# A change to a kernel

A Trainium2 kernel in raw Bass. Each change is traced through the code before it is run; then its result is given, and at the end why.

## The inputs

The reference program's inputs, by name, type and shape:

~~~text
x: float32 [2, 2048, 512]
ctx_1024: float32 [2, 154, 512]
itok_BxS2_4_31999: int32 [2, 154]
ctxb_2048x64: float32 [2, 154, 64]
mask_BxS2_ik0: int32 [2, 154]
L0_xattn_A: float32 [64, 64]
L0_xattn_Bmat: float32 [512, 64]
L0_xattn_Cmat: float32 [64, 512]
L0_xattn_W_in: float32 [512, 512]
L0_xattn_b_in: float32 [512]
L0_xattn_W_qkv: float32 [1536, 512]
L0_xattn_b_qkv: float32 [1536]
L0_xattn_W_o: float32 [512, 512]
L0_xattn_b_o: float32 [512]
L0_xattn_W_prog: float32 [512, 64]
L0_xattn_b_prog: float32 [512]
L0_xattn_g1: float32 [512]
L0_xattn_beta1: float32 [512]
L0_xattn_g2: float32 [512]
L0_xattn_beta2: float32 [512]
L1_xattn_Wq: float32 [512, 1024]
L1_xattn_bq: float32 [1024]
L1_xattn_Wk: float32 [512, 1024]
L1_xattn_bk: float32 [1024]
L1_xattn_Wv: float32 [512, 1024]
L1_xattn_bv: float32 [1024]
L1_xattn_Wo: float32 [1024, 512]
L1_xattn_bo: float32 [512]
L1_xattn_gamma: float32 [512]
L1_xattn_beta: float32 [512]
~~~

## The kernel

This version passes the check below. Parts that the changes do not touch are left out, as marked.

~~~python
from collections import Counter
from contextlib import ExitStack
import concourse.bass as bass
from concourse import mybir
F32 = mybir.dt.float32
F32R = mybir.dt.float32r
I32 = mybir.dt.int32
ALU = mybir.AluOpType
ACT = mybir.ActivationFunctionType
AX_X = mybir.AxisListType.X
P = 128
D = 512
KC = D // P
BATCH, SEQ = 2, 2048
TOKENS = BATCH * SEQ
BLOCK = 512
TILES = BLOCK // P
NBLK = TOKENS // BLOCK
BLK_PER_BATCH = SEQ // BLOCK
SLOTS = 2 * TILES
KEYS = 154
MAIN = P
REM = KEYS - MAIN
GAP = 32
CW = 2 * MAIN + 2 * GAP
# ... lines 26 to 29 left out
STATE = 64
# ... lines 31 to 34 left out
CHUNK = 16
CHUNKS = SEQ // CHUNK
ROUNDS = 2
SETTLED = 2.0 ** -18
def load_row(row):
    return row.rearrange("(a n) -> a n", a=1).broadcast_to([P, row.shape[0]])
# ... lines 41 to 63 left out
        for kind, (step, phase) in TAIL[layer].items():
# ... lines 65 to 68 left out
    for kind, at in HEAD[layer].items():
# ... lines 70 to 88 left out
ALSO = {"SS": ("T", "drained"), "XT": ("T",), "OT": ("T",), "YT": ("T",),
        "XL": ("split", "drained"), "OL": ("split", "drained"), "YL": ("split", "drained"),
# ... lines 91 to 93 left out
    for kind, rel, idx in items:
        n[kind] += 1
        n.update(ALSO.get(kind, ()))
        if kind in ("LD", "ST"):
            n[kind, TILES * ((par + rel) % 2) + idx] += 1
    return n
class Item:
    def __init__(self, kind, blk, par, idx, seen, per=None, trip=0):
        self.kind, self.blk, self.par, self.idx = kind, blk, par, idx
# ... lines 103 to 109 left out
    def batch(self):
        return self.blk // BLK_PER_BATCH
    @property
    def tile(self):
        return self.blk * TILES + self.idx
# ... lines 115 to 117 left out
def walk(eng, plan):
    base = Counter()
    def straight(some, n, par):
        for kind, rel, idx in some:
# ... lines 122 to 128 left out
    with eng.Fori(0, trips, 1) as i:
# ... lines 130 to 137 left out
    yield from straight(plan.items(last=True), NBLK - 1, (NBLK - 1) % 2)
    yield from straight(plan.end(), NBLK - 1, (NBLK - 1) % 2)
def after(eng, sem, value):
    if isinstance(value, int) and value <= 0:
        return
    eng.wait_ge(sem, value)
class Chain:
    def __init__(self, eng, sem):
        self.eng, self.sem, self.n = eng, sem, 0
    def then(self, ins):
        self.n += 1
        ins.then_inc(self.sem, 1)
        self.eng.wait_ge(self.sem, self.n)
def product(nc, out, stationary, moving, start, stop):
    (sh, sl), (mh, ml) = stationary, moving
    nc.tensor.matmul(out, sh, mh, start=start, stop=False)
    nc.tensor.matmul(out, sh, ml, start=False, stop=False)
    return nc.tensor.matmul(out, sl, mh, start=False, stop=stop)
def build(nc, a, y_dram):
    scratch = nc.dram_tensor("x1_dram", (TOKENS, D), F32, kind="Internal").ap()
    with ExitStack() as ctx:
        sb, sem = makers(nc, ctx)
        keep = dict(
            ident=sb("ident", [P, P], F32),
# ... lines 162 to 167 stand in the diff
            sb0, _ = makers(nc, c0)
            l0 = attention_tensors(sb0, "0", KC)
            l0 |= dict(
                wu=[sb0(f"wu_{x}", [P, KC, P], F32R) for x in ("high", "low")],
                ubias=sb0("ubias", [P, 1], F32),
                mod=sb0("mod", [P, BATCH, D], F32),
            )
# ... lines 175 to 181 stand in the diff
            l1 |= dict(
                mask=sb1("mask", [P, BATCH, 2, KEYS], F32),
                gamma=sb1("gamma", [P, D], F32),
                beta=sb1("beta", [P, D], F32),
            )
            with ExitStack() as cs:
                scan_and_prepare_layer1(nc, cs, sem, a, keep, l1)
            with ExitStack() as cw:
                run_layer(nc, cw, sem, 1, keep, l1, scratch, y_dram)
def makers(nc, ctx):
    sb = lambda name, shape, dt: ctx.enter_context(nc.sbuf_tensor(name, shape, dt))
    sem = lambda name: ctx.enter_context(nc.semaphore(name))
    return sb, sem
def attention_tensors(sb, tag, pairs):
    width = pairs * P
    return dict(
        pairs=pairs,
        wq=[sb(f"wq{tag}_{x}", [P, KC, width], F32R) for x in ("high", "low")],
        wo=[sb(f"wo{tag}_{x}", [P, pairs, D], F32R) for x in ("high", "low")],
        nbq=sb(f"nbq{tag}", [P, pairs], F32),
        kbd=sb(f"kbd{tag}", [P, BATCH, pairs, PAIRW], F32),
        vm=sb(f"vm{tag}", [P, BATCH, width], F32),
        vr=sb(f"vr{tag}", [P, BATCH, pairs, P], F32),
        bo=sb(f"bo{tag}", [P, D], F32),
    )
def evacuate_keys(nc, bank, l, u, bias):
    for e, (main, rem) in enumerate(((0, MAIN), (KEYS + REM, KEYS))):
        rows = slice(HD * e, HD * e + HD)
        nc.scalar.activation(l["kbd"][rows, :, u, main:main + MAIN],
                             bank[rows, 0:2 * MAIN].rearrange("p (b k) -> p b k", b=BATCH),
                             ACT.Identity, bias=bias[rows])
        last = nc.scalar.activation(l["kbd"][rows, :, u, rem:rem + REM],
                                    bank[rows, 2 * MAIN:CW].rearrange("p (b k) -> p b k", b=BATCH)[:, :, 0:REM],
                                    ACT.Identity, bias=bias[rows])
    return last
def evacuate_values(nc, bank, l, group, col):
    if group < BATCH:
        return nc.scalar.activation(l["vm"][:, group, col:col + D], bank[:], ACT.Copy)
    first = col // P
    for b in range(BATCH):
        for e in range(2):
            src = bank[GAP * b:GAP * b + REM, :].rearrange("p (u e d) -> p u e d", e=2, d=HD)[:, :, e, :]
            last = nc.scalar.activation(l["vr"][GAP * e:GAP * e + REM, b, first:first + D // P,
                                                HD * e:HD * e + HD], src, ACT.Copy)
    return last
def context_columns(group):
    return slice(group * MAIN, group * MAIN + (MAIN if group < BATCH else 2 * GAP))
def context_transposes(nc, bank, src, group, ident):
    w = MAIN if group < BATCH else 2 * GAP
    for k in range(KC):
        last = nc.tensor.transpose(bank[:, w * k:w * k + w], src[0:w, group, P * k:P * k + P], ident[0:w, 0:w])
    return last
def split_weight(nc, dve, l_pair, src, done):
    high, low = l_pair
    nc.vector.tensor_copy(high, src).then_inc(done[0], 1)
    done[1] += 1
    dve.wait_ge(done[0], done[1])
    nc.vector.tensor_tensor(low, src, high.bitcast(F32), ALU.subtract).then_inc(done[0], 1)
    done[1] += 1
def prepare_layer0(nc, ctx, sem, a, keep, l0):
# ... lines 242 to 248 stand in the diff
    vbo = sb("values_bias_through_wo", [P, D], F32)
    wb = sb("wb", [P, NQKV], F32)
    bqkv = sb("bqkv_col", [P, NQKV], F32)
    wbias = sb("wbias", [P, NQKV], F32)
    vb_wide = sb("vb_wide", [P, KC, P], F32)
    cx, cxn = sb("cx", [P, 3, D], F32), sb("cxn", [P, 3, D], F32)
# ... lines 255 to 261 stand in the diff
    pp, ppr = sb("pp", [P, BATCH, 64], F32), sb("pp_rem", [P, BATCH, 64], F32)
    wp, wpt = sb("wprog", [P, KC, 64], F32), sb("wprogT", [64, D], F32)
    bp = sb("bprog_row", [P, D], F32)
    ones = sb("ones", [P, P], F32)
    mean, mean_wide = sb("mean", [64, BATCH], F32), sb("mean_wide", [64, BATCH, P], F32)
    ctx_in, row_in, small_in, win_in = sem("p_ctx_in"), sem("p_row_in"), sem("p_small_in"), sem("p_win_in")
    w_in = [sem(f"p_w_in{i}") for i in range(4)]
    padded, zeroed, consts, pool_step = sem("p_padded"), sem("p_zeroed"), sem("p_consts"), sem("p_pool_step")
    ctx_stats, ctx_normed, dve_step, scaled = sem("p_ctx_stats"), sem("p_ctx_normed"), sem("p_dve_step"), sem("p_scaled")
    biases, filled, drained, split = sem("p_biases"), sem("p_filled"), sem("p_drained"), sem("p_split")
    mean_ready, vb_ready = sem("p_mean_ready"), sem("p_vb_ready")
    jobs = [("ctxT", g) for g in range(3)] + [("wT", r) for r in range(KC, NQKV)]
    jobs += [("keys", u) for u in range(KC)] + [("values", g) for g in range(3)]
    jobs += [("wT", r) for r in list(range(KC)) + list(range(NQKV, NQKV + KC))]
    jobs += [("aa", 0), ("wprogT", 0), ("mean", 0), ("wu", 0), ("ubias", 0), ("mod", 0), ("mod", 1), ("bo", 0)]
    after_job = {job: n + 1 for n, job in enumerate(jobs)}
    rows_order = list(range(KC, NQKV)) + list(range(KC))
    after_row = {r: n + 1 for n, r in enumerate(rows_order)}
    SMALL = 16 * 14
    block = ctx.enter_context(nc.Block())
    @block.sync
    def _(sp):
        sp.wait_ge(padded, 1)
        for b in range(BATCH):
            sp.dma_start(cx[:, b, :], a["ctx"][b, 0:MAIN, :]).then_inc(ctx_in, 16)
            sp.dma_start(cx[GAP * b:GAP * b + REM, 2, :], a["ctx"][b, MAIN:KEYS, :]).then_inc(ctx_in, 16)
        sp.dma_start(g1[:], load_row(a["g1"])).then_inc(row_in, 16)
        sp.dma_start(b1[:], load_row(a["beta1"])).then_inc(row_in, 16)
        wqkv = a["W_qkv"].rearrange("(m r p) n -> m p r n", p=P, r=KC)
        for m in (1, 2, 0):
            sp.dma_start(nat[:, KC * m:KC * m + KC, :], wqkv[m]).then_inc(w_in[m], 16)
        sp.dma_start(nat[:, NQKV:, :], a["W_o"].rearrange("(r p) n -> p r n", p=P)).then_inc(w_in[3], 16)
    @block.scalar
    def _(act):
        act.dma_start(bqkv[:], a["b_qkv"].rearrange("(c p) -> p c", p=P), allow_slow_non_contiguous=True).then_inc(small_in, 16)
        act.dma_start(g2[:], a["g2"].rearrange("(c p) -> p c", p=P), allow_slow_non_contiguous=True).then_inc(small_in, 16)
        act.dma_start(b2[:], a["beta2"].rearrange("(c p) -> p c", p=P), allow_slow_non_contiguous=True).then_inc(small_in, 16)
        act.dma_start(b_in[:], a["b_in"].rearrange("(c p) -> p c", p=P), allow_slow_non_contiguous=True).then_inc(small_in, 16)
        for e in range(2):
            act.dma_start(a2[:, STATE * e:STATE * (e + 1)], a["A"]).then_inc(small_in, 16)
            act.dma_start(keep["cc"][STATE * e:STATE * (e + 1), :], a["Cmat"]).then_inc(small_in, 16)
        act.dma_start(pp[:], a["pp"][:, 0:MAIN, :].rearrange("b p n -> p b n")).then_inc(small_in, 16)
        act.dma_start(wp[:], a["W_prog"].rearrange("(c p) n -> p c n", p=P)).then_inc(small_in, 16)
        act.dma_start(bp[:], load_row(a["b_prog"])).then_inc(small_in, 16)
        act.dma_start(l0["bo"][:], load_row(a["b_o"])).then_inc(small_in, 16)
# ... lines 307 to 313 stand in the diff
            if kind == "ctxT":
                cols = context_columns(i)
                w = cols.stop - cols.start
                last = nc.scalar.activation(ct[:, :, cols], x[:, 0:KC * w].rearrange("p (k c) -> p k c", k=KC), ACT.Copy)
            elif kind == "wT":
                m, r = divmod(i, KC)
                last = nc.scalar.activation(wt[:, m, :, P * r:P * r + P], x[:].rearrange("p (k c) -> p k c", k=KC), ACT.Copy)
            elif kind == "keys":
                if i == 0:
                    act.wait_ge(biases, 1)
                    act.wait_ge(zeroed, 2)
                last = evacuate_keys(nc, x, l0, i, wbias[:, KC + i:KC + i + 1])
            elif kind == "values":
                last = evacuate_values(nc, x, l0, i, 0)
            elif kind == "aa":
                last = nc.scalar.activation(keep["aa"][:], x[:, 0:STATE], ACT.Copy)
            elif kind == "wprogT":
                last = nc.scalar.activation(wpt[:], x[0:64, :], ACT.Copy)
            elif kind == "mean":
                last = nc.scalar.activation(mean[:], x[0:64, 0:BATCH], ACT.Copy, scale=1.0 / KEYS)
            elif kind == "wu":
                last = nc.scalar.activation(wur[:], x[:].rearrange("p (c n) -> p c n", c=KC), ACT.Copy)
            elif kind == "ubias":
                last = nc.scalar.activation(l0["ubias"][:], x[:, 0:1], ACT.Copy)
            elif kind == "mod":
                last = nc.scalar.activation(l0["mod"][:, i, :], x[:], ACT.Copy)
            elif kind == "bo":
                last = nc.scalar.activation(vbo[:], x[:], ACT.Copy)
            last.then_inc(drained, 1)
    @block.gpsimd
    def _(pool):
        nc.gpsimd.memset(cx[0:2 * GAP, 2, :], 0.0).then_inc(padded, 1)
        nc.gpsimd.memset(bm[:], 0.0).then_inc(padded, 1)
        nc.gpsimd.memset(ppr[:], 0.0).then_inc(padded, 1)
        nc.gpsimd.memset(ident[:], 0.0).then_inc(pool_step, 1)
        nc.gpsimd.memset(half[:], -0.5).then_inc(pool_step, 1)
        pool.wait_ge(pool_step, 2)
        nc.gpsimd.affine_select(out=ident[:], in_=ident[:], compare_op=ALU.not_equal, fill=1.0, base=0,
                                pattern=[[-1, P]], channel_multiplier=1).then_inc(consts, 1)
        nc.gpsimd.memset(ones[:], 1.0).then_inc(consts, 1)
        nc.gpsimd.memset(l0["kbd"][:], 0.0).then_inc(zeroed, 1)
        nc.gpsimd.memset(l0["vr"][:], 0.0).then_inc(zeroed, 1)
# ... lines 356 to 358 left out
        for g in range(3):
            w = MAIN if g < BATCH else 2 * GAP
            nc.gpsimd.tensor_scalar(cxn[0:w, g, :], cx[0:w, g, :], mv[0:w, g, 0:1], rstd[0:w, g:g + 1],
                                    ALU.subtract, ALU.mult).then_inc(ctx_normed, 1)
        pool.wait_ge(ctx_normed, 3)
        nc.gpsimd.memset(keep["hu"][0:STATE, :, :], 0.0).then_inc(pool_step, 1)
        pool.wait_ge(pool_step, 4)
        nc.gpsimd.memset(keep["hu"][STATE:P, :, 0:1], 0.0)
    @block.vector
    def _(dve):
        step = Chain(dve, dve_step)
        step.then(nc.vector.memset(mv[:], 1.0))
        dve.wait_ge(ctx_in, 64)
        for g in range(3):
            w = MAIN if g < BATCH else 2 * GAP
            step.then(nc.vector.bn_stats(stats[0:w, g, :], cx[0:w, g, :]))
            step.then(nc.vector.bn_aggr(mv[0:w, g, :], stats[0:w, g, :]))
        nc.vector.tensor_scalar(mv[:, :, 1], mv[:, :, 1], EPS, None, ALU.add).then_inc(ctx_stats, 1)
        dve.wait_ge(row_in, 32)
        for r in rows_order:
# ... lines 379 to 382 left out
            nc.vector.tensor_tensor(nat[:, r, :], nat[:, r, :], g1[:], ALU.mult).then_inc(scaled, 1)
            if r == NQKV - 1:
                dve.wait_ge(small_in, SMALL)
                nc.vector.tensor_tensor(wbias[:, KC:], bqkv[:, KC:], wb[:, KC:], ALU.add).then_inc(biases, 1)
        step.then(nc.vector.tensor_tensor(wbias[:, 0:KC], bqkv[:, 0:KC], wb[:, 0:KC], ALU.add))
        nc.vector.tensor_scalar(l0["nbq"][:], wbias[:, 0:KC], -SCALE, None, ALU.mult)
        dve.wait_ge(consts, 2)
        dve.wait_ge(biases, 1)
        for k in range(KC):
            nc.vector.tensor_scalar(vb_wide[:, k, :], ones[:], wbias[:, 2 * KC + k:2 * KC + k + 1], None,
                                    ALU.mult).then_inc(vb_ready, 1)
        done = [split, 0]
        dve.wait_ge(drained, after_job["wT", KC - 1])
        split_weight(nc, dve, [w[:] for w in l0["wq"]], wt[:, 0], done)
        dve.wait_ge(drained, after_job["wT", NQKV + KC - 1])
        split_weight(nc, dve, [w[:] for w in l0["wo"]], wt[:, 3], done)
        dve.wait_ge(drained, after_job["mean", 0])
        for b in range(BATCH):
            nc.vector.tensor_scalar(mean_wide[:, b, :], ones[0:64, :], mean[:, b:b + 1], None,
                                    ALU.mult).then_inc(mean_ready, 1)
        dve.wait_ge(drained, after_job["wu", 0])
# ... lines 404 to 407 left out
        for b in range(BATCH):
            dve.wait_ge(drained, after_job["mod", b])
            nc.vector.tensor_tensor(l0["mod"][:, b, :], l0["mod"][:, b, :], bp[:], ALU.add)
        dve.wait_ge(drained, after_job["bo", 0])
        nc.vector.tensor_tensor(l0["bo"][:], l0["bo"][:], vbo[:], ALU.add)
    @block.tensor
    def _(pe):
        pe.wait_ge(consts, 2)
        for n, (kind, i) in enumerate(jobs):
            after(pe, drained, n - 7)
            x = bank[n % 8]
            if kind == "ctxT":
                pe.wait_ge(ctx_normed, i + 1)
                last = context_transposes(nc, x, cxn, i, ident)
            elif kind == "wT":
                if i < NQKV:
# ... lines 424 to 426 left out
                for k in range(KC):
                    last = nc.tensor.transpose(x[:, P * k:P * k + P], nat[:, i, P * k:P * k + P], ident[:])
            elif kind == "keys":
                if i == 0:
                    pe.wait_ge(drained, after_job["wT", 2 * KC - 1])
                for k in range(KC):
                    last = nc.tensor.matmul(x[:, 0:CW], wt[:, 1, k, P * i:P * i + P], ct[:, k, :],
                                            start=(k == 0), stop=(k == KC - 1))
            elif kind == "values":
                if i == 0:
                    pe.wait_ge(drained, after_job["wT", NQKV - 1])
                cols = context_columns(i)
                for k in range(KC):
                    last = nc.tensor.matmul(x[0:cols.stop - cols.start, :], ct[:, k, cols], wt[:, 2, k, :],
                                            start=(k == 0), stop=(k == KC - 1))
            elif kind == "aa":
                pe.wait_ge(small_in, SMALL)
                last = nc.tensor.transpose(x[:, 0:STATE], a2[:], ident[0:STATE, 0:STATE])
            elif kind == "wprogT":
                for k in range(KC):
                    last = nc.tensor.transpose(x[0:64, P * k:P * k + P], wp[:, k, :], ident[:])
            elif kind == "mean":
                for b in range(BATCH):
                    nc.tensor.matmul(x[0:64, b:b + 1], pp[:, b, :], ones[:, 0:1], start=True, stop=False)
                    last = nc.tensor.matmul(x[0:64, b:b + 1], ppr[:, b, :], ones[:, 0:1], start=False, stop=True)
            elif kind == "wu":
                pe.wait_ge(win_in, 16)
                for c in range(KC):
                    for k in range(KC):
                        last = nc.tensor.matmul(x[:, P * c:P * c + P], win[:, k, P * c:P * c + P], bm[:, k, :],
                                                start=(k == 0), stop=(k == KC - 1))
            elif kind == "ubias":
                pe.wait_ge(drained, after_job["wu", 0])
                for k in range(KC):
                    nc.tensor.matmul(x[:, 0:1], bm[:, k, :], b_in[:, k:k + 1], start=(k == 0), stop=False)
                    last = nc.tensor.matmul(x[:, 0:1], wur[:, k, :], b2[:, k:k + 1], start=False, stop=(k == KC - 1))
            elif kind == "mod":
                pe.wait_ge(mean_ready, i + 1)
                last = nc.tensor.matmul(x[:], mean_wide[:, i, :], wpt[:], start=True, stop=True)
            elif kind == "bo":
                pe.wait_ge(vb_ready, KC)
                for k in range(KC):
                    last = nc.tensor.matmul(x[:], vb_wide[:, k, :], wt[:, 3, k, :], start=(k == 0), stop=(k == KC - 1))
            last.then_inc(filled, 1)
def scan_and_prepare_layer1(nc, ctx, sem, a, keep, l1):
    sb, _ = makers(nc, ctx)
# ... lines 473 to 510 stand in the diff
        sp.dma_start(bv[:], a["bv"].rearrange("(c p) -> p c", p=P), allow_slow_non_contiguous=True).then_inc(small_in, 16)
# ... lines 512 to 521 stand in the diff
        nc.gpsimd.memset(ones[:], 1.0).then_inc(consts, 1)
        nc.gpsimd.memset(l1["kbd"][:], 0.0).then_inc(zeroed, 1)
        nc.gpsimd.memset(l1["vr"][:], 0.0).then_inc(zeroed, 1)
    @block.tensor
    def _(pe):
        def scan_step(t, s):
            for b in range(BATCH):
# ... lines 529 to 537 stand in the diff
        pe.wait_ge(flag_ready, 1)
        unsettled = pe.value_load(flag[0:1, 0:1], min_val=0, max_val=1)
        with pe.If(unsettled > 0):
# ... lines 541 to 574 stand in the diff
            for b in range(BATCH):
                act.wait_ge(z_ready, BATCH * s + b + 1)
# ... lines 577 to 597 stand in the diff
                last = nc.scalar.activation(ct[:, :, cols], x[:, 0:KC * w].rearrange("p (k c) -> p k c", k=KC), ACT.Copy)
            elif kind == "keys":
                if i == 0:
                    act.wait_ge(small_in, SMALL)
                    act.wait_ge(zeroed, 2)
# ... lines 603 to 621 stand in the diff
            nc.vector.tensor_scalar(l1["mask"][:, :, min(h, 1), dst:dst + n], mask_in[:, :, src:src + n], 0, MASKED,
                                    ALU.is_equal, ALU.mult)
        dve.wait_ge(h_ready, BATCH + BATCH * SCAN_STEPS)
        dve.wait_ge(ends_kept, 1)
        now = state[0:STATE, :, :, CHUNK - 1]
        step.then(nc.vector.tensor_tensor(diff[:], now, ends[:], ALU.subtract))
        step.then(nc.vector.tensor_tensor(diff[:], diff[:], diff[:], ALU.mult))
        step.then(nc.vector.tensor_tensor(ends[:], now, now, ALU.mult))
        step.then(nc.vector.tensor_reduce(limit[:], ends[:].rearrange("p b c -> p (b c)"), AX_X, ALU.max))
        step.then(nc.vector.tensor_scalar(limit[:], limit[:], SETTLED * SETTLED, None, ALU.mult))
        step.then(nc.vector.tensor_scalar(diff[:], diff[:], limit[:], None, ALU.is_le))
        nc.vector.tensor_reduce(good[:], diff[:].rearrange("p b c -> p (b c)"), AX_X, ALU.add).then_inc(goods_ready, 1)
# ... lines 634 to 653 stand in the diff
    cat = [sb(name(f"catT_{x}"), [P, KC, P], F32R) for x in ("high", "low")]
    least = sb(name("least"), [P, 4, 2], F32)
    sums = sb(name("sums"), [P, 2, 2 * KC], F32)
    inv = sb(name("inv"), [P, 2 * KC], F32)
    fix = sb(name("ln_constants"), [P, 2, 2], F32)
    rstd = sb(name("rstd"), [P, 2, 2], F32)
    stats, mv = sb(name("stats"), [P, 2, 6], F32), sb(name("mv"), [P, 2, 2], F32)
    if layer == 0:
        xn = sb(name("xn"), [P, 2, D], F32)
        yn = sb(name("yn"), [P, D], F32)
        out = sb(name("out"), [P, 2, D], F32)
    else:
        hs = sb(name("scan_tile"), [P, TILES, P], F32)
        mask = sb(name("mask_now"), [P, 2, KEYS], F32)
    S, PT, O, T, G, W = keep["bank"][0:2], keep["bank"][2], keep["bank"][3], keep["bank"][4:6], keep["bank"][6], keep["bank"][7]
    slot_in = [sem(name(f"slot_in{i}")) for i in range(SLOTS)]
    slot_out = [sem(name(f"slot_out{i}")) for i in range(2 if layer == 0 else SLOTS)]
    s = {x: sem(name(x)) for x in (
        "pads", "tile_step", "tile_stats", "tile_rstd", "tile_normed", "bias_added", "hs_ready",
        "SS_filled", "XT_filled", "OT_filled", "YT_filled", "T_high", "T_drained", "G_filled", "G_drained", "scores_ready", "least_ready",
        "probs_ready", "pt_filled", "pt_drained", "pv_done", "inverses", "heads_ready", "cat_used",
        "W_drained", "out_step", "out_stats", "out_rstd", "out_normed", "out_pool", "out_ready", "mask_ready",
        "passed_dve", "passed_pool")}
    plan = Plan(*places(layer))
    rows = lambda it: bass.ds(it.tile * P, P)
    hu_flat = hu[:].rearrange("p b s -> p (b s)")
    hu_cols = lambda it: bass.ds(it.tile * P + it.batch + 1, P)
    kbd = l["kbd"][:].rearrange("p b u c -> p (b u c)")
    vm = l["vm"][:].rearrange("p b c -> p (b c)")
    vr = l["vr"][:].rearrange("p b u c -> p (b u c)")
    block = ctx.enter_context(nc.Block())
    @block.sync
    def _(sp):
        for it in walk(sp, plan):
            if it.kind == "LD":
                if layer == 0:
                    after(sp, s["out_ready"], it.done("RN"))
# ... lines 691 to 696 stand in the diff
                    sp.dma_start(dst_dram[rows(it), :], out[:, it.idx % 2, :]).then_inc(slot_out[it.idx % 2], 16)
                else:
                    sp.dma_start(dst_dram[rows(it), :], ring[:, it.slot, :]).then_inc(slot_out[it.slot], 16)
        for i in range(len(slot_out)):
            sp.wait_ge(slot_out[i], 16 * (NBLK * TILES // len(slot_out)))
    @block.tensor
    def _(pe):
        def transposes(it, chunk):
            after(pe, s["T_drained"], it.done("T") - 1)
            for k in range(KC):
                last = nc.tensor.transpose(T[it.side("T")][:, P * k:P * k + P], chunk(k), ident[:])
            last.then_inc(s[it.kind + "_filled"], 1)
        for it in walk(pe, plan):
            if it.kind == "SS":
                pe.wait_ge(s["hs_ready"], it.done("SS") + 1)
                after(pe, s["T_drained"], it.done("T") - 1)
                nc.tensor.matmul(T[it.side("T")][:], hs[:, it.idx, :], cc[:], start=True, stop=True).then_inc(
                    s["SS_filled"], 1)
            elif it.kind == "XT":
                if layer == 0:
                    pe.wait_ge(s["tile_normed"], it.done("XT") + 1)
                    transposes(it, lambda k: xn[:, it.idx % 2, P * k:P * k + P])
                else:
                    pe.wait_ge(s["T_drained"], it.done("drained"))
                    transposes(it, lambda k: ring[:, it.slot, P * k:P * k + P])
            elif it.kind == "Q":
                if it.idx == 0:
                    pe.wait_ge(s["T_drained"], it.done("drained"))
                after(pe, s["G_drained"], it.done("G"))
                for k in range(KC):
                    last = product(nc, G[:], [w[:, k, P * it.idx:P * it.idx + P] for w in l["wq"]],
                                   [x[:, k, :] for x in xt], start=(k == 0), stop=(k == KC - 1))
                last.then_inc(s["G_filled"], 1)
            elif it.kind == "S":
                t, u = divmod(it.idx, U)
                if it.idx < U:
                    pe.wait_ge(s["G_drained"], it.done("G"))
                after(pe, s["probs_ready"], it.done("S") - 1)
                nc.tensor.matmul(S[it.idx % 2][:, 0:PAIRW], qt[it.par][:, u, P * t:P * t + P],
                                 kbd[:, bass.ds(it.batch * (U * PAIRW) + u * PAIRW, PAIRW)],
                                 start=True, stop=True).then_inc(s["scores_ready"], 1)
            elif it.kind == "PT":
                pe.wait_ge(s["probs_ready"], it.done("PT") + 1)
                after(pe, s["pt_drained"], it.done("PT"))
                side = it.idx % 2
                for n, col in enumerate((0, SECOND + REM, MAIN)):
                    last = nc.tensor.transpose(PT[:, P * n:P * n + P], probs[:, side, col:col + P], ident[:])
                last.then_inc(s["pt_filled"], 1)
            elif it.kind == "PV":
                u, side = it.idx % U, it.idx % 2
                first, col = it.idx % KC == 0, P * (it.idx % KC)
                pe.wait_ge(s["pt_drained"], it.done("PV") + 1)
                if first:
                    after(pe, s["heads_ready"], it.done("ON"))
                nc.tensor.matmul(O[:, col:col + P], pt[:, side, 2 * P:3 * P],
                                 vr[:, bass.ds(it.batch * (U * P) + u * P, P)], start=first, stop=False)
                for h in range(2):
                    last = nc.tensor.matmul(O[:, col + HD * h:col + HD * h + HD], pt[:, side, P * h:P * h + P],
                                            vm[:, bass.ds(it.batch * (U * P) + u * P + HD * h, HD)],
# ... lines 756 to 760 left out
            elif it.kind == "WO":
                part = it.idx % 2 if layer else 0
                pe.wait_ge(s["T_drained"], it.done("drained"))
                if part == 0:
                    tile = it.done("WO") if layer == 0 else it.blk * TILES + it.idx // 2
                    after(pe, s["W_drained"], tile)
# ... lines 767 to 773 left out
            elif it.kind == "U":
                pe.wait_ge(s["T_drained"], it.done("drained"))
                after(pe, s["G_drained"], it.done("G"))
# ... lines 777 to 781 left out
    def _(act):
        bank_T = [t[:].rearrange("p (k c) -> p k c", k=KC) for t in T]
        act.wait_ge(s["pads"], 4)
        for it in walk(act, plan):
            if it.kind in ("XT", "OT", "YT"):
# ... lines 787 to 793 left out
                nc.scalar.activation(dst, bank_T[it.side("T")], ACT.Copy).then_inc(s["T_high"], 1)
# ... lines 795 to 798 left out
            elif it.kind == "U":
                act.wait_ge(s["cat_used"], it.done("cat_read") + 1)
                nc.scalar.activation(hu_flat[STATE:P, hu_cols(it)], G[STATE:P, 0:P], ACT.Identity,
                                     bias=l["ubias"][STATE:P]).then_inc(s["G_drained"], 1)
# ... lines 803 to 813 left out
    def _(dve):
        bank_T = [t[:].rearrange("p (k c) -> p k c", k=KC) for t in T]
        def statistics(which, x, step, count, ready):
            nc.vector.bn_stats(stats[:, which, :], x).then_inc(step, 1)
            dve.wait_ge(step, count + 1)
            dve.sem_inc(s["passed_dve"], 1)
            nc.vector.bn_aggr(mv[:, which, :], stats[:, which, :]).then_inc(ready, 1)
        for it in walk(dve, plan):
# ... lines 822 to 825 left out
            elif it.kind == "SS":
                dve.wait_ge(slot_in[it.slot], 16 * it.done(("LD", it.slot)))
                dve.wait_ge(s["SS_filled"], it.done("SS") + 1)
                nc.vector.tensor_tensor(ring[:, it.slot, :], T[it.side("T")][:], ring[:, it.slot, :], ALU.add).then_inc(s["T_drained"], 1)
            elif it.kind in ("XL", "OL", "YL"):
                dve.wait_ge(s["T_high"], it.done("split") + 1)
                high, low = ([x[:, :, P * it.idx:P * it.idx + P] for x in xt] if it.kind == "XL" else [x[:] for x in cat])
                nc.vector.tensor_tensor(low, bank_T[it.side("drained")], high.bitcast(F32), ALU.subtract).then_inc(s["T_drained"], 1)
            elif it.kind == "S":
                if layer == 1 and it.idx == 0:
# ... lines 836 to 838 left out
                    dve.wait_ge(s["mask_ready"], it.blk + 1)
# ... lines 840 to 846 left out
                else:
                    for h in range(2):
                        cols = bank_S[:, KEYS * h:KEYS * h + KEYS]
# ... lines 850 to 856 left out
            elif it.kind == "ON":
# ... lines 858 to 860 left out
                nc.vector.tensor_tensor(heads[:].rearrange("p (h d) -> p h d", d=HD), O[:].rearrange("p (h d) -> p h d", d=HD),
                                        inv[:].unsqueeze(2).to_broadcast([P, 2 * KC, HD]), ALU.mult).then_inc(s["heads_ready"], 1)
            elif it.kind == "RD":
# ... lines 864 to 866 left out
                nc.vector.tensor_tensor(x, W[:], x, ALU.add).then_inc(s["W_drained"], 1)
# ... lines 868 to 873 left out
    def _(pool):
# ... lines 875 to 878 left out
        def normalised(which, out, x, step, count, done):
            nc.gpsimd.tensor_tensor(rstd[:, which, :], mv[:, which, :], fix[:, 0, :], ALU.add).then_inc(step, 1)
            pool.wait_ge(step, 4 * count + 1)
            nc.gpsimd.tensor_tensor(rstd[:, which, 1:2], rstd[:, which, 1:2], fix[:, 1, 1:2], ALU.pow).then_inc(step, 1)
            pool.wait_ge(step, 4 * count + 2)
            nc.gpsimd.tensor_tensor(rstd[:, which, 0:1], rstd[:, which, 0:1], rstd[:, which, 1:2], ALU.mult).then_inc(step, 1)
            pool.wait_ge(step, 4 * count + 3)
            nc.gpsimd.tensor_tensor(rstd[:, which, 0:1], rstd[:, which, 0:1], fix[:, 1, 0:1], ALU.mult).then_inc(step, 1)
            pool.wait_ge(step, 4 * count + 4)
# ... lines 888 to 890 left out
            nc.gpsimd.tensor_scalar(out, x, rstd[:, which, 1:2], rstd[:, which, 0:1], ALU.mult, ALU.add).then_inc(done, 1)
        for it in walk(pool, plan):
            if it.kind == "LN":
# ... lines 894 to 897 left out
                nc.gpsimd.tensor_tensor(x, x, l["bo"][:], ALU.add).then_inc(s["bias_added"], 1)
# ... lines 899 to 901 left out
            elif it.kind == "XT" and layer == 1:
                x = ring[:, it.slot, :]
                pool.wait_ge(s["XT_filled"], it.done("XT") + 1)
                nc.gpsimd.tensor_tensor(x, x, l["bo"][:], ALU.add).then_inc(s["bias_added"], 1)
            elif it.kind == "RN":
# ... lines 907 to 910 left out
                if layer == 0:
                    after(pool, slot_out[it.idx % 2], (2 * it.blk + it.idx // 2) * 16)
                    pool.sem_inc(s["passed_pool"], 1)
                    nc.gpsimd.tensor_tensor(out[:, it.idx % 2, :], x, l["mod"][:].rearrange("p b n -> p (b n)")[:, bass.ds(it.batch * D, D)],
                                            ALU.add).then_inc(s["out_ready"], 1)
                else:
                    nc.gpsimd.tensor_tensor(x, x, l["gamma"][:], ALU.mult).then_inc(s["out_pool"], 1)
                    pool.wait_ge(s["out_pool"], tile + 1)
                    nc.gpsimd.tensor_tensor(x, x, l["beta"][:], ALU.add).then_inc(s["out_ready"], 1)
# ... lines 920 to 945 left out
~~~

## The check

Each version is built for the chip and then run in the instruction-level simulator with its race detector on. The run must end, and the outputs must be finite and agree with the reference within bounds. A version can fail by a data race, a semaphore race, a deadlock, NaN or inf, wrong values, a read of memory that it has not written, or a refusal by the build. The simulator fills memory that was never written with NaN and refuses most reads of bytes that still belong to an earlier tile. The race detector takes semaphore waits and drains, with what follows from them, as order. Queue order serves between TensorE's matmuls and transposes, except in the row-tile case below; on another engine it does not order a compute instruction's write after an earlier compute instruction's read, whatever the distance. It also counts as data races, when nothing orders them, two engines on one PSUM bank and 32-partition quadrant, reads included; two matmuls from different row tiles of one tiling mode into one bank and quadrant; and two Pool instructions in which different Q7 cores both read or both write the same 16 partitions, the cores being counted from each operand's start partition. A wait on an engine's compute instruction covers its earlier compute instructions. Most reads of SBUF or PSUM bytes last written under another tensor's name are refused, padding included.

## Change 1, to the kernel above

~~~diff
--- before.py
+++ after.py
@@ -162,6 +162,8 @@
             hu=sb("hu", [P, BATCH, 1 + SEQ], F32),
             aa=sb("aa", [P, STATE], F32),
             cc=sb("cc", [P, D], F32),
+            room=sb("room", [P, 3, KC * 2 * D], F32),
+            room_in=sem("room_in"),
             bank=[ctx.enter_context(nc.psum_tensor(f"bank{i}", [P, 512], F32)) for i in range(8)],
         )
         with ExitStack() as c0:
@@ -175,7 +177,8 @@
             with ExitStack() as cp:
                 prepare_layer0(nc, cp, sem, a, keep, l0)
             with ExitStack() as cw:
-                run_layer(nc, cw, sem, 0, keep, l0, a["x"], scratch)
+                run_layer(nc, cw, sem, 0, keep, l0, a["x"], scratch,
+                          [a[w].rearrange("(k p) n -> p k n", p=P) for w in ("Wk", "Wv", "Wo")])
         with ExitStack() as c1:
             sb1, _ = makers(nc, c1)
             l1 = attention_tensors(sb1, "1", 2 * KC)
@@ -242,7 +245,7 @@
     sb, _ = makers(nc, ctx)
     bank, ident = keep["bank"], keep["ident"]
     NQKV = 3 * KC
-    nat = sb("nat", [P, NQKV + KC, D], F32)
+    nat = keep["room"][:, 0:2, :].rearrange("p a (r n) -> p (a r) n", n=D)
     g1, b1 = sb("g1_row", [P, D], F32), sb("beta1_row", [P, D], F32)
     wt = sb("wt", [P, 4, KC, D], F32)
     product_out = sb("product_out", [P, D], F32)
@@ -255,7 +258,7 @@
     ct = sb("cnT", [P, KC, CW], F32)
     stats, mv = sb("ctx_stats", [P, 3, 6], F32), sb("ctx_mv", [P, 3, 2], F32)
     half, rstd = sb("ctx_minus_half", [P, 3], F32), sb("ctx_rstd", [P, 3], F32)
-    win, bm = sb("win", [P, KC, D], F32), sb("bm", [P, KC, P], F32)
+    win, bm = keep["room"][:, 2, 0:KC * D].rearrange("p (k n) -> p k n", n=D), sb("bm", [P, KC, P], F32)
     wur, wug = sb("wu_raw", [P, KC, P], F32), sb("wu_scaled", [P, KC, P], F32)
     g2, b2, b_in = sb("g2_col", [P, KC], F32), sb("beta2_col", [P, KC], F32), sb("b_in_col", [P, KC], F32)
     a2 = sb("a2", [STATE, 2 * STATE], F32)
@@ -307,7 +310,7 @@
         act.wait_ge(padded, 3)
         act.dma_start(ppr[0:REM, :, :], a["pp"][:, MAIN:KEYS, :].rearrange("b p n -> p b n")).then_inc(small_in, 16)
         act.dma_start(bm[:, :, STATE:P], a["Bmat"].rearrange("(c p) n -> p c n", p=P)).then_inc(small_in, 16)
-        act.dma_start(win[:], a["W_in"].rearrange("(c p) n -> p c n", p=P)).then_inc(win_in, 16)
+        act.dma_start(win, a["W_in"].rearrange("(c p) n -> p c n", p=P)).then_inc(win_in, 16)
         for n, (kind, i) in enumerate(jobs):
             act.wait_ge(filled, n + 1)
             x = bank[n % 8]
@@ -473,38 +476,43 @@
     bank, ident, hu, aa = keep["bank"], keep["ident"], keep["hu"], keep["aa"]
     U = l1["pairs"]
     W = U * P
-    stq, stk, sto = sb("wq1_f", [P, KC, W], F32), sb("wk1_f", [P, KC, W], F32), sb("wo1_f", [P, U, D], F32)
+    room = keep["room"]
+    stk, stv = (room[:, i, :].rearrange("p (k n) -> p k n", n=W) for i in range(2))
+    sto = room[:, 2, :].rearrange("p (k n) -> p k n", n=D)
+    stq = sb("wq1_f", [P, KC, W], F32)
     cx, ct = sb("cx1", [P, 3, D], F32), sb("cT", [P, KC, CW], F32)
-    bk, bv, bv_wide = sb("bk_col", [P, U], F32), sb("bv_col", [P, U], F32), sb("bv_wide", [P, 4, P], F32)
-    vbo = sb("values_bias_through_wo1", [P, D], F32)
+    bk, bv = sb("bk_col", [P, U], F32), sb("bv_col", [P, U], F32)
     ones = sb("ones1", [P, P], F32)
     mask_in = sb("mask_int", [P, BATCH, KEYS], I32)
     ends = sb("ends", [STATE, BATCH, CHUNKS], F32)
     diff, limit, good = sb("diff", [STATE, BATCH, CHUNKS], F32), sb("limit", [STATE, 1], F32), sb("good", [STATE, 1], F32)
     flag = sb("unsettled", [1, 1], I32)
-    wq_in, wk_in, wo_in, small_in, wv_in = (sem(f"s_{x}_in") for x in ("wq", "wk", "wo", "small", "wv"))
+    wq_in, small_in, beta_in = (sem(f"s_{x}_in") for x in ("wq", "small", "beta"))
     padded, zeroed, consts, dve_step = sem("s_padded"), sem("s_zeroed"), sem("s_consts"), sem("s_dve_step")
     z_ready, h_ready, ends_kept = sem("s_z_ready"), sem("s_h_ready"), sem("s_ends_kept")
     goods_ready, goods_summed, flag_ready = sem("s_goods_ready"), sem("s_goods_summed"), sem("s_flag_ready")
-    split, filled, drained, wide_ready = sem("s_split"), sem("s_filled"), sem("s_drained"), sem("s_wide_ready")
-    wide_used = sem("s_wide_used")
+    split, filled, drained = sem("s_split"), sem("s_filled"), sem("s_drained")
     jobs = [("ctxT", g) for g in range(3)] + [("keys", u) for u in range(U)]
     jobs += [("values", (g, half)) for half in range(W // D) for g in range(3)] + [("bo", 0)]
     after_job = {job: n + 1 for n, job in enumerate(jobs)}
     SMALL = 16 * (4 + 7)
     SCAN_STEPS = ROUNDS * CHUNK
+    JOB_BANKS = 5
+    FIRST_JOB = 4
+    def jobs_after(step):
+        if step is None:
+            return range((SCAN_STEPS - FIRST_JOB + 1) // 2, len(jobs))
+        n, odd = divmod(step - FIRST_JOB, 2)
+        return [n] if n >= 0 and not odd and n < len(jobs) else []
     before = hu[:, :, 0:SEQ].rearrange("p b (c s) -> p b c s", s=CHUNK)
     state = hu[:, :, 1:1 + SEQ].rearrange("p b (c s) -> p b c s", s=CHUNK)
     block = ctx.enter_context(nc.Block())
     @block.sync
     def _(sp):
-        sp.dma_start(stq[:], a["Wq"].rearrange("(k p) n -> p k n", p=P)).then_inc(wq_in, 16)
-        sp.dma_start(sto[:], a["Wo"].rearrange("(k p) n -> p k n", p=P)).then_inc(wo_in, 16)
         sp.wait_ge(padded, 1)
         for b in range(BATCH):
             sp.dma_start(cx[:, b, :], a["ctx"][b, 0:MAIN, :]).then_inc(small_in, 16)
             sp.dma_start(cx[GAP * b:GAP * b + REM, 2, :], a["ctx"][b, MAIN:KEYS, :]).then_inc(small_in, 16)
-        sp.dma_start(stk[:], a["Wk"].rearrange("(k p) n -> p k n", p=P)).then_inc(wk_in, 16)
         for b in range(BATCH):
             sp.dma_start(mask_in[:, b, :], load_row(a["mask"][b])).then_inc(small_in, 16)
         sp.dma_start(bk[:], a["bk"].rearrange("(c p) -> p c", p=P), allow_slow_non_contiguous=True).then_inc(small_in, 16)
@@ -512,10 +520,9 @@
         sp.dma_start(l1["nbq"][:], a["bq"].rearrange("(c p) -> p c", p=P), allow_slow_non_contiguous=True).then_inc(small_in, 16)
         sp.dma_start(l1["bo"][:], load_row(a["bo"])).then_inc(small_in, 16)
         sp.dma_start(l1["gamma"][:], load_row(a["gamma"])).then_inc(small_in, 16)
-        sp.wait_ge(split, 2)
-        sp.dma_start(stq[:], a["Wv"].rearrange("(k p) n -> p k n", p=P)).then_inc(wv_in, 16)
-        sp.dma_start(l1["beta"][:], load_row(a["beta"])).then_inc(wv_in, 16)
-        sp.wait_ge(wv_in, 32)
+        sp.dma_start(stq[:], a["Wq"].rearrange("(k p) n -> p k n", p=P)).then_inc(wq_in, 16)
+        sp.dma_start(l1["beta"][:], load_row(a["beta"])).then_inc(beta_in, 16)
+        sp.wait_ge(beta_in, 16)
     @block.gpsimd
     def _(pool):
         nc.gpsimd.memset(cx[0:2 * GAP, 2, :], 0.0).then_inc(padded, 1)
@@ -529,9 +536,37 @@
                 pe.wait_ge(h_ready, BATCH * s + b + 1)
                 nc.tensor.matmul(bank[b][0:STATE, 0:CHUNKS], aa[:], before[:, b, :, bass.ds(t, 1)],
                                  start=True, stop=True).then_inc(z_ready, 1)
-        with pe.Fori(0, ROUNDS, 1) as r:
-            with pe.Fori(0, CHUNK, 1) as t:
-                scan_step(t, r * CHUNK + t)
+        def run_job(n):
+            kind, i = jobs[n]
+            after(pe, drained, n - (JOB_BANKS - 1))
+            x = bank[3 + n % JOB_BANKS]
+            if kind == "ctxT":
+                pe.wait_ge(small_in, SMALL)
+                last = context_transposes(nc, x, cx, i, ident)
+            elif kind == "keys":
+                if i == 0:
+                    pe.wait_ge(keep["room_in"], 16 * 3)
+                    pe.wait_ge(drained, after_job["ctxT", 2])
+                for k in range(KC):
+                    last = nc.tensor.matmul(x[:, 0:CW], stk[:, k, P * i:P * i + P], ct[:, k, :],
+                                            start=(k == 0), stop=(k == KC - 1))
+            elif kind == "values":
+                group, part = i
+                cols = context_columns(group)
+                for k in range(KC):
+                    last = nc.tensor.matmul(x[0:cols.stop - cols.start, :], ct[:, k, cols], stv[:, k, D * part:D * part + D],
+                                            start=(k == 0), stop=(k == KC - 1))
+            elif kind == "bo":
+                for k in range(U):
+                    last = nc.tensor.matmul(x[:], bv[:, k:k + 1].to_broadcast([P, P]), sto[:, k, :],
+                                            start=(k == 0), stop=(k == U - 1))
+            last.then_inc(filled, 1)
+        for step in range(SCAN_STEPS):
+            scan_step(step % CHUNK, step)
+            for n in jobs_after(step):
+                run_job(n)
+        for n in jobs_after(None):
+            run_job(n)
         pe.wait_ge(consts, 1)
         pe.wait_ge(goods_ready, 1)
         nc.tensor.matmul(bank[2][0:1, 0:1], good[:], ones[0:STATE, 0:1], start=True, stop=True).then_inc(goods_summed, 1)
@@ -541,34 +576,6 @@
             with pe.Fori(0, CHUNKS - ROUNDS, 1) as r:
                 with pe.Fori(0, CHUNK, 1) as t:
                     scan_step(t, r * CHUNK + t + SCAN_STEPS)
-        for n, (kind, i) in enumerate(jobs):
-            after(pe, drained, n - 7)
-            x = bank[n % 8]
-            if kind == "ctxT":
-                pe.wait_ge(small_in, SMALL)
-                last = context_transposes(nc, x, cx, i, ident)
-            elif kind == "keys":
-                if i == 0:
-                    pe.wait_ge(wk_in, 16)
-                    pe.wait_ge(drained, after_job["ctxT", 2])
-                for k in range(KC):
-                    last = nc.tensor.matmul(x[:, 0:CW], stk[:, k, P * i:P * i + P], ct[:, k, :],
-                                            start=(k == 0), stop=(k == KC - 1))
-            elif kind == "values":
-                group, part = i
-                if i == (0, 0):
-                    pe.wait_ge(wv_in, 32)
-                cols = context_columns(group)
-                for k in range(KC):
-                    last = nc.tensor.matmul(x[0:cols.stop - cols.start, :], ct[:, k, cols], stq[:, k, D * part:D * part + D],
-                                            start=(k == 0), stop=(k == KC - 1))
-            elif kind == "bo":
-                for k in range(U):
-                    pe.wait_ge(wide_ready, k + 1)
-                    last = nc.tensor.matmul(x[:], bv_wide[:, k % 4, :], sto[:, k, :], start=(k == 0), stop=(k == U - 1))
-                    if k < U - 1:
-                        last.then_inc(wide_used, 1)
-            last.then_inc(filled, 1)
     @block.scalar
     def _(act):
         def scan_step(t, s):
@@ -577,21 +584,10 @@
                 nc.scalar.activation(state[0:STATE, b, :, bass.ds(t, 1)], bank[b][0:STATE, 0:CHUNKS].unsqueeze(2),
                                      ACT.Silu).then_inc(h_ready, 1)
         act.sem_inc(h_ready, BATCH)
-        for r in range(ROUNDS):
-            with act.Fori(0, CHUNK - 1, 1) as t:
-                scan_step(t, t + r * CHUNK)
-            if r == ROUNDS - 1:
-                act.wait_ge(ends_kept, 1)
-            scan_step(CHUNK - 1, CHUNK - 1 + r * CHUNK)
-        act.wait_ge(flag_ready, 1)
-        unsettled = act.value_load(flag[0:1, 0:1], min_val=0, max_val=1)
-        with act.If(unsettled > 0):
-            with act.Fori(0, CHUNKS - ROUNDS, 1) as r:
-                with act.Fori(0, CHUNK, 1) as t:
-                    scan_step(t, r * CHUNK + t + SCAN_STEPS)
-        for n, (kind, i) in enumerate(jobs):
+        def empty_bank(n):
+            kind, i = jobs[n]
             act.wait_ge(filled, n + 1)
-            x = bank[n % 8]
+            x = bank[3 + n % JOB_BANKS]
             if kind == "ctxT":
                 cols = context_columns(i)
                 w = cols.stop - cols.start
@@ -603,19 +599,32 @@
                 last = evacuate_keys(nc, x, l1, i, bk[:, i:i + 1])
             elif kind == "values":
                 last = evacuate_values(nc, x, l1, i[0], D * i[1])
-            elif kind == "bo":
-                last = nc.scalar.activation(vbo[:], x[:], ACT.Copy)
             last.then_inc(drained, 1)
+        for step in range(SCAN_STEPS):
+            if step == SCAN_STEPS - 1:
+                act.wait_ge(ends_kept, 1)
+            scan_step(step % CHUNK, step)
+            for n in jobs_after(step - 1):
+                empty_bank(n)
+        for n in list(jobs_after(SCAN_STEPS - 1)) + list(jobs_after(None)):
+            if jobs[n][0] != "bo":
+                empty_bank(n)
+        act.wait_ge(flag_ready, 1)
+        unsettled = act.value_load(flag[0:1, 0:1], min_val=0, max_val=1)
+        with act.If(unsettled > 0):
+            with act.Fori(0, CHUNKS - ROUNDS, 1) as r:
+                with act.Fori(0, CHUNK, 1) as t:
+                    scan_step(t, r * CHUNK + t + SCAN_STEPS)
     @block.vector
     def _(dve):
         step = Chain(dve, dve_step)
         done = [split, 0]
+        dve.wait_ge(keep["room_in"], 16 * 3)
+        split_weight(nc, dve, [w[:] for w in l1["wo"]], sto, done)
+        dve.wait_ge(h_ready, BATCH + BATCH * (ROUNDS - 1) * CHUNK)
+        nc.vector.tensor_copy(ends[:], state[0:STATE, :, :, CHUNK - 1]).then_inc(ends_kept, 1)
         dve.wait_ge(wq_in, 16)
         split_weight(nc, dve, [w[:] for w in l1["wq"]], stq[:], done)
-        dve.wait_ge(h_ready, BATCH + BATCH * (ROUNDS - 1) * CHUNK)
-        nc.vector.tensor_copy(ends[:], state[0:STATE, :, :, CHUNK - 1]).then_inc(ends_kept, 1)
-        dve.wait_ge(wo_in, 16)
-        split_weight(nc, dve, [w[:] for w in l1["wo"]], sto[:], done)
         dve.wait_ge(small_in, SMALL)
         step.then(nc.vector.tensor_scalar(l1["nbq"][:], l1["nbq"][:], -SCALE, None, ALU.mult))
         for h, (dst, src, n) in enumerate(((0, 0, KEYS), (REM, 0, MAIN), (0, MAIN, REM))):
@@ -634,20 +643,20 @@
         dve.wait_ge(goods_summed, 1)
         nc.vector.tensor_scalar(flag[:], bank[2][0:1, 0:1], float(STATE * BATCH * CHUNKS) - 0.5, None,
                                 ALU.is_lt).then_inc(flag_ready, 1)
-        dve.wait_ge(consts, 1)
-        for k in range(U):
-            after(dve, wide_used, k - 3)
-            nc.vector.tensor_scalar(bv_wide[:, k % 4, :], ones[:], bv[:, k:k + 1], None, ALU.mult).then_inc(wide_ready, 1)
-        dve.wait_ge(drained, after_job["bo", 0])
-        nc.vector.tensor_tensor(l1["bo"][:], l1["bo"][:], vbo[:], ALU.add)
-def run_layer(nc, ctx, sem, layer, keep, l, src_dram, dst_dram):
+        dve.wait_ge(filled, after_job["bo", 0])
+        nc.vector.tensor_tensor(l1["bo"][:], l1["bo"][:], bank[3 + (after_job["bo", 0] - 1) % JOB_BANKS][:], ALU.add)
+def run_layer(nc, ctx, sem, layer, keep, l, src_dram, dst_dram, next_weights=()):
     sb, _ = makers(nc, ctx)
     name = lambda x: f"{x}_l{layer}"
     U = l["pairs"]
     hu, cc, ident = keep["hu"], keep["cc"], keep["ident"]
-    ring = sb(name("ring"), [P, SLOTS, D], F32)
+    if layer == 0:
+        ring = sb(name("ring"), [P, SLOTS, D], F32)
+        qt = [sb(name(f"qT{i}"), [P, U, BLOCK], F32) for i in range(2)]
+    else:
+        ring = keep["room"][:, 0, :].rearrange("p (s n) -> p s n", n=D)
+        qt = [keep["room"][:, 1 + i, :].rearrange("p (u n) -> p u n", n=BLOCK) for i in range(2)]
     xt = [sb(name(f"xT_{x}"), [P, KC, BLOCK], F32R) for x in ("high", "low")]
-    qt = [sb(name(f"qT{i}"), [P, U, BLOCK], F32) for i in range(2)]
     probs = sb(name("probs"), [P, 2, PW], F32)
     pt = sb(name("probsT"), [P, 2, 3 * P], F32)
     heads = sb(name("heads"), [P, D], F32)
@@ -691,6 +700,8 @@
                 else:
                     after(sp, slot_out[it.slot], 16 * it.done(("ST", it.slot)))
                 sp.dma_start(ring[:, it.slot, :], src_dram[rows(it), :]).then_inc(slot_in[it.slot], 16)
+                if next_weights and isinstance(it.blk, int) and it.blk == 1 and it.idx < 3:
+                    sp.dma_start(keep["room"][:, it.idx, :].rearrange("p (k n) -> p k n", n=next_weights[it.idx].shape[2]), next_weights[it.idx]).then_inc(keep["room_in"], 16)
             elif it.kind == "ST":
                 sp.wait_ge(s["out_ready"], it.done("ST") + 1)
                 if layer == 0:
~~~

### Trace

**Step 1. The hunks in order.**
- `keep`: new `room` [P, 3, 4096] F32 and new semaphore `room_in`.
- `build`: layer 0's `run_layer` gets three weight views, Wk, Wv, Wo.
- `prepare_layer0`: `nat` becomes a view of `room[:, 0:2]`, `win` a view of `room[:, 2]`. The DMA of `win` drops its `[:]`.
- Scan: `stk`, `stv`, `sto` become views of `room`. `bv_wide`, `vbo` and five semaphores go, and `beta_in` comes. JOB_BANKS = 5, FIRST_JOB = 4, `jobs_after`.
- Scan sync: the Wk, Wo and Wv loads go, and `wq_in` moves later.
- Scan PE and ACT: loops unrolled with jobs between steps, on banks 3 to 7.
- Scan DVE: order changed; the `bo` sum is read from PSUM.
- `run_layer`: layer 1's `ring` and `qt` lie in `room`; sync issues the three weight loads beside LD of block 1.

**Step 2. Shapes of the views.**
One row of `room` is 4·2·512 = 4096 elements. `nat` needs 16·512 = 8192, which is two rows; the strides of `a` and `r` (4096 and 8·512) merge. `win` needs 2048. With W = 1024, `stk` and `stv` are [P, 4, 1024]; `sto` is [P, 8, 512]. The loads reshape by `shape[2]`: 1024, 1024, 512, in the order 0, 1, 2, so Wk, Wv and Wo land where `stk`, `stv` and `sto` look. Layer 1's `ring` is 8·512 and each `qt` is 8·512. All fit exactly.

**Step 3. Does it fit SBUF?**
`keep` is 512 + 16392 + 256 + 2048 + 49152 = 68360 B.
Layer 1 tensors, taking PAIRW as 308 (its line is left out, but the key columns end at 180 + 128): 32768·2 + 32 + 19712 + 8192·2 + 2048 + 2464 + 4096 = 110272. The sum is 178632.
Scan adds 16384 + 6144 + 5120 + 64 + 512 + 1232 + 1024 + 1024 + 12 = 31516, giving 210148; padding adds roughly 100.
Layer 1's run adds `xt` 16384, `probs` about 2512, `pt` 3072, `heads` 2048, `cat` 4096, `hs` 2048, `mask` 1232 and about 256 small, giving about 210280.
The Trainium skill puts the usable space at about 208 KiB, 212992 B. Both peaks fit with about 2.7 KB left.
Layer 0: `l0` is 61076. Preparation adds about 75072, for 204508. Its run adds about 71.5 KB, for about 200.8 KB. Both fit.

**Step 4. Are the loads into `room` ordered with its earlier users?**
`nat` and `win` are used only in the preparation block. The loads are issued in the following block, whose start follows the earlier block's end. Layer 0's `ring` and `qt` keep their own tensors, so nothing in that run touches `room`. The readers are PE, `pe.wait_ge(keep["room_in"], 16 * 3)` before the first keys job, and DVE with the same wait before reading `sto`. Three DMAs share one semaphore, but the wait is for the full 48, so no partial mix can meet it. Values and `bo` jobs come later on PE than the keys wait. The bytes stay under the name `room`.

**Step 5. Are all three loads issued?**
The condition is `isinstance(it.blk, int) and it.blk == 1 and it.idx < 3`. Block 1's LD must come from a straight part. The printed code ends with block 7 straight, leaving seven blocks for a loop of static parity; loads carry `rel`, so a peeled block 0 would yield block 1's loads with an integer. The deciding lines of `walk` and the plan are left out. If they were inside the Fori, `room_in` would stay at 0 and the scan would hang. No printed line shows that.

**Step 6. Job schedule.**
Jobs: 3 + 8 + 6 + 1 = 18. `jobs_after(4)` = [0], `jobs_after(6)` = [1], `jobs_after(30)` = [13], `jobs_after(31)` = []; None gives range(14, 18). Every job appears once.
ACT empties job n after scan step 5 + 2n: job 0 at step 5, job 13 at step 31, then 14, 15, 16; `bo` is skipped. Steps −1 to 3 give a negative n and an empty list.

**Step 7. Can PE and ACT block each other?**
PE job n waits for `drained` ≥ n − 4. Job 5 (step 14) needs 1, given after ACT step 5. Job 13 (step 30) needs 9, given by job 8 at ACT step 21. Job 17 needs 13, from job 12 at step 29. Job 3 at PE step 10 needs `drained` 3, from job 2 at ACT step 9, whose z comes from PE step 9, already issued. ACT step 31 waits for `ends_kept`; DVE gives it after `room_in` and `h_ready` ≥ 34, reached at step 15. DVE's `wq_in` wait comes after that copy. No cycle appears.

**Step 8. PSUM banks.**
Scan uses banks 0 and 1, the goods sum bank 2, jobs 3 + n % 5. Job n reuses job n−5's bank after `drained` ≥ n−4, exactly its evacuation. `bo` is n = 17, bank 5. DVE reads 3 + 17 % 5 = 5 after `filled` ≥ 18. ACT's last three jobs use banks 7, 3 and 4, and the conditional scan uses 0 and 1. No collision pair remains.

**Step 9. Scan state.**
PE step s waits for `h_ready` ≥ 2s + b + 1; the initial 2 plus the earlier steps give just that. Of the unrolled steps, step 31 alone overwrites column 15 after `ends`, and ACT waits for `ends_kept` first. The conditional scan on ACT starts after `flag_ready`, by which time DVE has finished reading `now`; PE's also follows `flag_ready`.

**Step 10. Removed waits and counts.**
`small_in`: 4 context + 2 mask + bk, bv, nbq, bo, gamma = 11, equal to 4 + 7. `beta` has its own wait on sync. Without `bv_wide`, DVE needs no `consts`; PE keeps `pe.wait_ge(consts, 1)`. Is `bv` ready for PE? Job 0 waits for SMALL. DVE has waited for SMALL before adding to `l1["bo"]`.

**Step 11. The new operands.**
`bv[:, k:k+1].to_broadcast([P, P])` as stationary has dim 0 over partitions and a zero element step. The Trainium skill describes an operand as step and count pairs, which can hold this, and states no ban on a zero step. The product is the sum of bv·Wo on every row, as before. The DVE add has one PSUM and one SBUF input, which is legal.

**Step 12. Weighing.**
No certain fault is found. The riskiest new access is the read of `room` in the scan, closed by `wait_ge(keep["room_in"], 16 * 3)`. The residue is the hidden `walk` (possible hang), the narrow SBUF margin, and the broadcast stationary operand. The forecast is a pass.

Verdict before the run: it passes the check (chance of passing: 80 in 100).

### Result

The version passed the check.

## Why change 1 passed

A near version deadlocked:

~~~text
DeadlockException: Deadlock detected!
simulate(): machine quiescent with 47 timeline(s) still parked — deadlock:
  core 0 I-5521: parked on SemWait { wait: SyncWait { sync_type: semaphore, id: 183, ant_name: Some("s_wide_ready"), wait_mode: sem_ge_imm, wait_value: Some(1), wait_reg: None }, receive_overhead_ns: 29 }
  core 0 I-5792: parked on SemWait { wait: SyncWait { sync_type: semaphore, id: 179, ant_name: Some("s_flag_ready"), wait_mode: sem_ge_imm, wait_value: Some(1), wait_reg: None }, receive_overhead_ns: 4 }
[cut]
~~~

From that version to this one:

~~~diff
--- before.py
+++ after.py
@@ -482,5 +482,5 @@
     stq = sb("wq1_f", [P, KC, W], F32)
     cx, ct = sb("cx1", [P, 3, D], F32), sb("cT", [P, KC, CW], F32)
-    bk, bv, bv_wide = sb("bk_col", [P, U], F32), sb("bv_col", [P, U], F32), sb("bv_wide", [P, 4, P], F32)
+    bk, bv = sb("bk_col", [P, U], F32), sb("bv_col", [P, U], F32)
     ones = sb("ones1", [P, P], F32)
     mask_in = sb("mask_int", [P, BATCH, KEYS], I32)
@@ -492,6 +492,5 @@
     z_ready, h_ready, ends_kept = sem("s_z_ready"), sem("s_h_ready"), sem("s_ends_kept")
     goods_ready, goods_summed, flag_ready = sem("s_goods_ready"), sem("s_goods_summed"), sem("s_flag_ready")
-    split, filled, drained, wide_ready = sem("s_split"), sem("s_filled"), sem("s_drained"), sem("s_wide_ready")
-    wide_used = sem("s_wide_used")
+    split, filled, drained = sem("s_split"), sem("s_filled"), sem("s_drained")
     jobs = [("ctxT", g) for g in range(3)] + [("keys", u) for u in range(U)]
     jobs += [("values", (g, half)) for half in range(W // D) for g in range(3)] + [("bo", 0)]
@@ -560,8 +559,6 @@
             elif kind == "bo":
                 for k in range(U):
-                    pe.wait_ge(wide_ready, k + 1)
-                    last = nc.tensor.matmul(x[:], bv_wide[:, k % 4, :], sto[:, k, :], start=(k == 0), stop=(k == U - 1))
-                    if k < U - 1:
-                        last.then_inc(wide_used, 1)
+                    last = nc.tensor.matmul(x[:], bv[:, k:k + 1].to_broadcast([P, P]), sto[:, k, :],
+                                            start=(k == 0), stop=(k == U - 1))
             last.then_inc(filled, 1)
         for step in range(SCAN_STEPS):
@@ -647,8 +644,4 @@
         nc.vector.tensor_scalar(flag[:], bank[2][0:1, 0:1], float(STATE * BATCH * CHUNKS) - 0.5, None,
                                 ALU.is_lt).then_inc(flag_ready, 1)
-        dve.wait_ge(consts, 1)
-        for k in range(U):
-            after(dve, wide_used, k - 3)
-            nc.vector.tensor_scalar(bv_wide[:, k % 4, :], ones[:], bv[:, k:k + 1], None, ALU.mult).then_inc(wide_ready, 1)
         dve.wait_ge(filled, after_job["bo", 0])
         nc.vector.tensor_tensor(l1["bo"][:], l1["bo"][:], bank[3 + (after_job["bo", 0] - 1) % JOB_BANKS][:], ALU.add)
~~~

The easiest place to break is the order on the TensorE queue. All jobs, `("bo", 0)` among them, now stand before `nc.tensor.matmul(bank[2][0:1, 0:1], good[:], ...)`, which gives `goods_summed`. In the near version the `bo` job first ran `pe.wait_ge(wide_ready, k + 1)`. VectorE incremented `wide_ready` only after `dve.wait_ge(goods_summed, 1)` and the write of `flag`. So TensorE waited for a VectorE write that waited for a later TensorE matmul.

The message fits: one instruction is parked on `s_wide_ready` at value 1, the first trip of the `bo` loop. Another is parked on `s_flag_ready`; it is likely ScalarE's wait, since TensorE never reaches its own. VectorE's wait on `goods_summed` would be in the cut part.

The passing version reads `bv[:, k:k + 1].to_broadcast([P, P])` directly. `bv` comes by DMA, counted in `small_in`, and job 0 already waited for SMALL. VectorE touches the `bo` bank only at `dve.wait_ge(filled, after_job["bo", 0])`, after `flag`. TensorE therefore reaches the goods matmul with nothing owed to it from behind that matmul.

Before the change the job loop, with the same `wide_ready` waits, came after the goods matmul, and that order protected it. The deciding rule comes from the code: in-order queues whose waits form a cycle never finish.

On a chip. No chip run of this version is shown, and a pass in the simulator leaves that open.

The trace in hindsight. The forecast was right. Steps 7, 10 and 11 carried it, but none followed the chain that matters, from `goods_summed` through the flag to the `bo` job. Step 7 tested job waits against `drained`, `room_in`, `h_ready` and `ends_kept`; Step 10 noted that `bv` needs only SMALL. Step 5 rested on left-out lines of `walk` and the plan, and Step 3 inferred PAIRW and took `probs` as about 2512 bytes. Step 4 took the order between blocks without a printed line. The pass settles for the simulator that the three loads are issued, that the space suffices, and that the build takes the broadcast stationary operand.

To carry over. When a job is moved ahead of another instruction on the same engine's queue, list every semaphore that the job waits for and check that no increment that the awaited count needs stands, on its own engine, behind a wait for that later instruction, directly or through other engines.
